# A change to a kernel

A Trainium2 kernel in raw Bass. Each change is traced through the code before it is run; then its result is given, and at the end why.

## The inputs

From the reference program:

~~~python
kernel_name = 'mk_cond_seq_d1_seqx_r4_31f89e'
~~~

The reference program's inputs, by name, type and shape:

~~~text
x: float32 [8, 512, 256]
cond_2048: float32 [8, 512]
mask_BxSx1_fk1: float32 [8, 512, 1]
L0_cond_ln_w: float32 [256]
L0_cond_ln_b: float32 [256]
L0_cond_Wq: float32 [256, 256]
L0_cond_bq: float32 [256]
L0_cond_Wk: float32 [256, 256]
L0_cond_bk: float32 [256]
L0_cond_Wv: float32 [256, 256]
L0_cond_bv: float32 [256]
L0_cond_W_emb: float32 [512, 512]
L0_cond_b_emb: float32 [512]
L0_cond_ln2_w: float32 [256]
L0_cond_ln2_b: float32 [256]
L0_cond_W_out: float32 [256, 256]
L0_cond_b_out: float32 [256]
~~~

## The kernel

This version passes the check below.

~~~python
from contextlib import ExitStack
import concourse.bass as bass
from concourse import mybir
ALU = mybir.AluOpType
ACT = mybir.ActivationFunctionType
AX = mybir.AxisListType
F32 = mybir.dt.float32
F32R = mybir.dt.float32r
I32 = mybir.dt.int32
P = 128
HEADS = 8
EPS = 1e-5
MASKED = -1000000.0
LOWEST = -3.0e38
RSQRT_MAGIC = 0x5F3759DF
NEWTON = 3
NEWTON_OPS = 4
def block(nc, x, cond, mask, ln_w, ln_b, Wq, bq, Wk, bk, Wv, bv, W_emb, b_emb, ln2_w, ln2_b, W_out, b_out, out):
    B, S, D = x.shape
    TE = cond.shape[1]
    T = S // P
    C = D // P
    DH = D // HEADS
    HC = P // DH
    KE = TE // P
    ME = 2 * D // P
    assert T == 4 and C == 2 and DH == 32 and B >= 4
    x_rows = x.rearrange("b (p t) d -> b p (t d)", t=T)
    out_rows = out.rearrange("b (p t) d -> b p (t d)", t=T)
    mask_rows = mask.rearrange("b s o -> b (s o)")
    with ExitStack() as ctx:
        def sb(name, shape, dt=F32):
            return ctx.enter_context(nc.sbuf_tensor(name, shape, dt))
        def sem(name):
            return ctx.enter_context(nc.semaphore(name))
        bank = [ctx.enter_context(nc.psum_tensor(f"bank{n}", [P, 512], F32)) for n in range(8)]
        K_BANKS = [0, 1]
        QV_BANKS = [2, 3, 4, 5]
        KT_BANKS = [0, 1]
        YT_BANKS = [6, 7]
        QT_BANKS = [2, 3]
        ATT_BANK = 0
        XT_BANKS = [4, 5]
        O_BANKS = [0, 1]
        Y_BANKS = [2, 3, 6, 7]
        COLS_BANK, EMB_T_BANK, EMB_BANK, BIAS_ROW_BANK, BIAS_COL_BANK = 0, 1, 7, 6, 2
        ident = sb("ident", [P, P])
        head_block = sb("head_block", [P, HC, DH])
        ones = sb("ones", [P, P], F32R)
        wk_raw, wk_s = sb("wk_raw", [P, C, D]), sb("wk_s", [P, C, D])
        wk_hi, wk_lo = sb("wk_hi", [P, C, D], F32R), sb("wk_lo", [P, C, D], F32R)
        wqv_raw, wqv_s = sb("wqv_raw", [P, C, 2 * D]), sb("wqv_s", [P, C, 2 * D])
        wqv_hi, wqv_lo = sb("wqv_hi", [P, C, 2 * D], F32R), sb("wqv_lo", [P, C, 2 * D], F32R)
        wo_raw = sb("wo_raw", [P, C, D])
        wo_hi, wo_lo = sb("wo_hi", [P, C, D], F32R), sb("wo_lo", [P, C, D], F32R)
        vectors = [("ln_w", ln_w, C), ("ln_b", ln_b, C), ("bk", bk, C), ("ln2_w", ln2_w, C), ("ln2_b", ln2_b, C),
                   ("b_emb", b_emb, ME)]
        VR = sum(rows for _, _, rows in vectors)
        vec_rows, vec_cols = sb("vec_rows", [VR, P]), sb("vec_cols", [P, VR])
        col, at = {}, 0
        for name, _, rows in vectors:
            col[name] = vec_cols[:, at:at + rows]
            at += rows
        ln_w_col, ln_b_col, bk_in, ln2_w_col, ln2_b_col, b_emb_col = (
            col[name] for name in ("ln_w", "ln_b", "bk", "ln2_w", "ln2_b", "b_emb"))
        bk_col = sb("bk_col", [P, C])
        bqv_in = sb("bqv_in", [1, 2 * D])
        bqv_row = sb("bqv_row", [1, 2 * D])
        bqv_parts = sb("bqv_parts", [P, 2 * D], F32R)
        bo_all = sb("bo_all", [P, D])
        w_emb = sb("w_emb", [P, KE, 2 * D])
        cond_sb, cond_tanh, cond_silu2 = sb("cond_sb", [B, TE]), sb("cond_tanh", [B, TE]), sb("cond_silu2", [B, TE])
        cond_T = sb("cond_T", [P, KE, B])
        emb_T = sb("emb_T", [P, ME, B])
        half_gain, half_shift = sb("half_gain", [P, C, B]), sb("half_shift", [P, C, B])
        mod_scale, mod_shift = sb("mod_scale", [P, C, B]), sb("mod_shift", [P, C, B])
        mask_col = sb("mask_col", [P, B, T])
        x_all = sb("x_all", [P, B, T, D])
        mask_raw, mask_add = sb("mask_raw", [P, S]), sb("mask_add", [P, T, P])
        stats1, mv1, var1, rstd1, newt1 = (sb("stats1", [P, T, 6]), sb("mv1", [P, T, 2]), sb("var1", [P, T]),
                                           sb("rstd1", [P, T]), sb("newt1", [P, T]))
        stats2, mv2, var2, rstd2, newt2 = (sb("stats2", [P, T, 6]), sb("mv2", [P, T, 2]), sb("var2", [P, T]),
                                           sb("rstd2", [P, T]), sb("newt2", [P, T]))
        bits1, bits2 = sb("bits1", [P, T], I32), sb("bits2", [P, T], I32)
        xhat = sb("xhat", [P, T, D])
        xT_hi, xT_lo = sb("xT_hi", [P, C, S], F32R), sb("xT_lo", [P, C, S], F32R)
        k_exp = sb("k_exp", [P, C, S])
        k_max, k_shift, k_bias, k_sum, k_rsum = (sb("k_max", [P, C]), sb("k_shift", [P, C]), sb("k_bias", [P, C]),
                                                 sb("k_sum", [P, C]), sb("k_rsum", [P, C]))
        k_sb, v_sb = sb("k_sb", [P, T, D]), sb("v_sb", [P, T, D])
        q_max = sb("q_max", [P, T, HEADS])
        q_exp = sb("q_exp", [P, T, D])
        qT = sb("qT", [P, C, S])
        att = sb("att", [P, C, P + HC])
        q_rsum = sb("q_rsum", [P, T, HEADS])
        y_sb = sb("y_sb", [P, T, D])
        mean_rstd, y_bias = sb("mean_rstd", [P, T]), sb("y_bias", [P, T])
        h_full, h_tanh = sb("h_full", [P, C, S]), sb("h_tanh", [P, C, S])
        h_hi, h_lo = sb("h_hi", [P, C, S], F32R), sb("h_lo", [P, C, S], F32R)
        x_in, mask_in, stored = sem("x_in"), sem("mask_in"), sem("stored")
        cond_in, wk_in, wqv_in, wo_in, rows_in, bias_rows_in, emb_in, maskcol_in, bo_in = (
            sem("cond_in"), sem("wk_in"), sem("wqv_in"), sem("wo_in"), sem("rows_in"), sem("bias_rows_in"), sem("emb_in"),
            sem("maskcol_in"), sem("bo_in"))
        ident_zero, ident_ready, consts_ready = sem("ident_zero"), sem("ident_ready"), sem("consts_ready")
        cols_mm, cols_ready = sem("cols_mm"), sem("cols_ready")
        w_scaled, w_hi_ready, w_lo_ready = sem("w_scaled"), sem("w_hi_ready"), sem("w_lo_ready")
        bias_mm, bias_step, bias_ready = sem("bias_mm"), sem("bias_step"), sem("bias_ready")
        cond_tanh_ready, cond_silu_ready, cond_T_mm, cond_T_ready, emb_mm, emb_step, mod_ready = (
            sem("cond_tanh_ready"), sem("cond_silu_ready"), sem("cond_T_mm"), sem("cond_T_ready"), sem("emb_mm"),
            sem("emb_step"), sem("mod_ready"))
        xT_mm, k_mm, qv_mm, kT_mm, qT_mm, att_mm, y_mm, yT_mm, o_mm = (
            sem("xT_mm"), sem("k_mm"), sem("qv_mm"), sem("kT_mm"), sem("qT_mm"), sem("att_mm"), sem("y_mm"),
            sem("yT_mm"), sem("o_mm"))
        ln1_step, seed1, xhat_ready, xT_lo_ready = sem("ln1_step"), sem("seed1"), sem("xhat_ready"), sem("xT_lo_ready")
        k_masked, k_step, k_bias_ready = sem("k_masked"), sem("k_step"), sem("k_bias_ready")
        q_max_ready, q_shifted = sem("q_max_ready"), sem("q_shifted")
        rsum_ready, att_ready = sem("rsum_ready"), sem("att_ready")
        y_rsum_ready, y_ready, ln2_step, seed2 = sem("y_rsum_ready"), sem("y_ready"), sem("ln2_step"), sem("seed2")
        h_ready, out_ready = sem("h_ready"), sem("out_ready")
        xT_hi_ready, k_exp_ready, q_exp_ready, v_ready, k_ready, qT_ready, tanh_ready, h_hi_ready = (
            sem("xT_hi_ready"), sem("k_exp_ready"), sem("q_exp_ready"), sem("v_ready"), sem("k_ready"),
            sem("qT_ready"), sem("tanh_ready"), sem("h_hi_ready"))
        mask_ready, newton1_step, rstd1_ready, newton2_step, rstd2_ready, yhat_ready, h_lo_ready, x_biased = (
            sem("mask_ready"), sem("newton1_step"), sem("rstd1_ready"), sem("newton2_step"), sem("rstd2_ready"),
            sem("yhat_ready"), sem("h_lo_ready"), sem("x_biased"))
        mean_rstd_ready, y_bias_ready = sem("mean_rstd_ready"), sem("y_bias_ready")
        passed = sem("passed")
        program = ctx.enter_context(nc.Block())
        def await_then(eng, semaphore, value):
            eng.wait_ge(semaphore, value)
            eng.sem_inc(passed, 1)
        @program.sync
        def _(sp):
            def load_x(n):
                sp.dma_start(x_all[:, bass.ds(n, 1)].rearrange("p a t d -> p (a t d)"),
                             x_rows[bass.ds(n, 1)].rearrange("a p n -> (a p) n")).then_inc(x_in, 16)
            def load_mask(n):
                sp.dma_start(mask_raw[:], mask_rows[bass.ds(n, 1)].broadcast_to([P, S])).then_inc(mask_in, 16)
            def store(n):
                sp.wait_ge(out_ready, n * C + C)
                sp.dma_start(out_rows[bass.ds(n, 1)].rearrange("a p n -> (a p) n"),
                             x_all[:, bass.ds(n, 1)].rearrange("p a t d -> p (a t d)")).then_inc(stored, 16)
            load_x(0)
            sp.dma_start(wk_raw[:], Wk.rearrange("(c p) n -> p c n", p=P)).then_inc(wk_in, 16)
            sp.dma_start(wqv_raw[:, :, 0:D], Wq.rearrange("(c p) n -> p c n", p=P)).then_inc(wqv_in, 16)
            sp.dma_start(wqv_raw[:, :, D:2 * D], Wv.rearrange("(c p) n -> p c n", p=P)).then_inc(wqv_in, 16)
            load_mask(0)
            sp.dma_start(wo_raw[:], W_out.rearrange("(c p) n -> p c n", p=P)).then_inc(wo_in, 16)
            with sp.Fori(1, B) as n:
                sp.wait_ge(x_in, n * 16)
                load_x(n)
            for n in (1, 2):
                sp.wait_ge(mask_ready, n)
                load_mask(n)
            with sp.Fori(3, B) as n:
                sp.wait_ge(mask_ready, n)
                load_mask(n)
                store(n - 3)
            for n in range(B - 3, B - 1):
                store(n)
            for b in range(2):
                sp.wait_ge(out_ready, C * (B - 1) + b + 1)
                tiles = slice(b * T // 2, (b + 1) * T // 2)
                sp.dma_start(out_rows[B - 1][:, tiles.start * D:tiles.stop * D],
                             x_all[:, B - 1, tiles].rearrange("p t d -> p (t d)")).then_inc(stored, 16)
            sp.wait_ge(stored, 16 * (B + 1))
        @program.tensor
        def _(pe):
            def split_product(out_ap, stationary, moving, last=None):
                for c in range(C):
                    s_hi, s_lo = stationary(c)
                    m_hi, m_lo = moving(c)
                    nc.tensor.matmul(out_ap, lhsT=s_hi, rhs=m_hi, start=c == 0, stop=False)
                    nc.tensor.matmul(out_ap, lhsT=s_hi, rhs=m_lo, start=False, stop=False)
                    ins = nc.tensor.matmul(out_ap, lhsT=s_lo, rhs=m_hi, start=False, stop=c == C - 1 and last is None)
                if last is not None:
                    ins = nc.tensor.matmul(out_ap, lhsT=last[0], rhs=last[1], start=False, stop=True)
                return ins
            def tokens(t):
                return slice(t * P, (t + 1) * P)
            def channels(c):
                return slice(c * P, (c + 1) * P)
            def transpose_x(n):
                pe.wait_ge(xhat_ready, n * T + T)
                for c in range(C):
                    for t in range(T):
                        ins = nc.tensor.transpose(bank[XT_BANKS[c]][:, tokens(t)], xhat[:, t, channels(c)], ident[:])
                    ins.then_inc(xT_mm, 1)
            def project_k(n):
                pe.wait_ge(xT_lo_ready, n * C + C)
                for m in range(C):
                    split_product(bank[K_BANKS[m]][:, :],
                                  lambda c: (wk_hi[:, c, channels(m)], wk_lo[:, c, channels(m)]),
                                  lambda c: (xT_hi[:, c, :], xT_lo[:, c, :])).then_inc(k_mm, 1)
            def project_qv(n, t, first):
                if not first and t < 2:
                    pe.wait_ge(y_ready, n * T - T + t + 1)
                split_product(bank[QV_BANKS[t]][:, :],
                              lambda c: (xT_hi[:, c, tokens(t)], xT_lo[:, c, tokens(t)]),
                              lambda c: (wqv_hi[:, c, :], wqv_lo[:, c, :]),
                              last=(ones[:], bqv_parts[:])).then_inc(qv_mm, 1)
            def transpose_k(n, out):
                if out:
                    pe.wait_ge(out_ready, n * C - C)
                pe.wait_ge(k_exp_ready, n * C + C)
                for t in range(T):
                    for c in range(C):
                        ins = nc.tensor.transpose(bank[KT_BANKS[t // 2]][:, (t % 2) * D + c * P:(t % 2) * D + (c + 1) * P],
                                                  k_exp[:, c, tokens(t)], ident[:])
                    if t % 2 == 1:
                        ins.then_inc(kT_mm, 1)
            def transpose_y(n):
                pe.wait_ge(yhat_ready, n * T + T)
                for c in range(C):
                    for t in range(T):
                        ins = nc.tensor.transpose(bank[YT_BANKS[c]][:, tokens(t)], y_sb[:, t, channels(c)], ident[:])
                    ins.then_inc(yT_mm, 1)
            def transpose_q(n):
                pe.wait_ge(q_exp_ready, n * T + T)
                pe.wait_ge(v_ready, n * T + 2)
                for c in range(C):
                    for t in range(T):
                        ins = nc.tensor.transpose(bank[QT_BANKS[c]][:, tokens(t)], q_exp[:, t, channels(c)], ident[:])
                    ins.then_inc(qT_mm, 1)
            def attend_k_v(n):
                pe.wait_ge(k_ready, n * 2 + 2)
                pe.wait_ge(v_ready, n * T + T)
                for c in range(C):
                    for t in range(T):
                        ins = nc.tensor.matmul(bank[ATT_BANK][:, channels(c)], lhsT=k_sb[:, t, channels(c)],
                                               rhs=v_sb[:, t, channels(c)], start=t == 0, stop=t == T - 1)
                ins.then_inc(att_mm, 1)
            def attend_q(n, first):
                pe.wait_ge(qT_ready, n * C + C)
                pe.wait_ge(att_ready, n * C + C)
                for t in range(T):
                    if t == 2 and not first:
                        pe.wait_ge(tanh_ready, n * C)
                    if t == 3 and first:
                        pe.wait_ge(emb_step, 1)
                    for c in range(C):
                        ins = nc.tensor.matmul(bank[Y_BANKS[t]][:, c * (P + HC):(c + 1) * (P + HC)],
                                               lhsT=qT[:, c, tokens(t)], rhs=att[:, c, :], start=True, stop=True)
                    ins.then_inc(y_mm, 1)
            def project_out(n, at_end=False):
                pe.wait_ge(h_lo_ready, n * C + C)
                if at_end:
                    pe.wait_ge(out_ready, n * C)
                else:
                    pe.wait_ge(k_masked, n * C + 3 * C)
                for t in range(T):
                    ins = split_product(bank[O_BANKS[t // 2]][:, (t % 2) * D:(t % 2 + 1) * D],
                                        lambda c: (h_hi[:, c, tokens(t)], h_lo[:, c, tokens(t)]),
                                        lambda c: (wo_hi[:, c, :], wo_lo[:, c, :]))
                    if t % 2 == 1:
                        ins.then_inc(o_mm, 1)
            def bias_products():
                pe.wait_ge(wqv_in, 32)
                for m in range(C):
                    for c in range(C):
                        nc.tensor.matmul(bank[BIAS_COL_BANK][:, m:m + 1], lhsT=wk_raw[:, c, channels(m)],
                                         rhs=ln_b_col[:, c:c + 1], start=c == 0, stop=c == C - 1)
                for c in range(C):
                    ins = nc.tensor.matmul(bank[BIAS_ROW_BANK][0:1, :], lhsT=ln_b_col[:, c:c + 1],
                                           rhs=wqv_raw[:, c, :], start=c == 0, stop=c == C - 1)
                ins.then_inc(bias_mm, 1)
            def embed():
                pe.wait_ge(cond_silu_ready, 1)
                for k in range(KE):
                    ins = nc.tensor.transpose(bank[EMB_T_BANK][:, k * B:(k + 1) * B], cond_silu2[:, k * P:(k + 1) * P],
                                              ident[0:B, 0:B])
                ins.then_inc(cond_T_mm, 1)
                pe.wait_ge(cond_T_ready, 1)
                pe.wait_ge(emb_in, 16)
                for m in range(ME):
                    for k in range(KE):
                        ins = nc.tensor.matmul(bank[EMB_BANK][:, m * B:(m + 1) * B], lhsT=w_emb[:, k, m * P:(m + 1) * P],
                                               rhs=cond_T[:, k, :], start=k == 0, stop=k == KE - 1)
                ins.then_inc(emb_mm, 1)
            def step(i, first=False, out=True, last=False):
                project_qv(i, 0, first)
                project_qv(i, 1, first)
                if out:
                    project_out(i - 2)
                project_qv(i, 2, first)
                project_qv(i, 3, first)
                transpose_k(i, out)
                if not first:
                    transpose_y(i - 1)
                transpose_q(i)
                attend_k_v(i)
                if not last:
                    transpose_x(i + 1)
                attend_q(i, first)
                if not last:
                    project_k(i + 1)
            pe.wait_ge(ident_ready, 1)
            pe.wait_ge(rows_in, 16 * len(vectors))
            nc.tensor.transpose(bank[COLS_BANK][:, 0:VR], vec_rows[:], ident[0:VR, 0:VR]).then_inc(cols_mm, 1)
            embed()
            transpose_x(0)
            pe.wait_ge(cols_ready, 1)
            bias_products()
            pe.wait_ge(w_lo_ready, 1)
            project_k(0)
            pe.wait_ge(w_lo_ready, 2)
            pe.wait_ge(bias_ready, 2)
            step(0, first=True, out=False)
            step(1, out=False)
            with pe.Fori(2, B - 1) as i:
                step(i)
            step(B - 1, last=True)
            project_out(B - 2, at_end=True)
            transpose_y(B - 1)
            project_out(B - 1, at_end=True)
        @program.vector
        def _(dve):
            def average(n, stats, mv, step_sem):
                await_then(dve, step_sem, n * 4 + 1)
                for t in range(T):
                    ins = nc.vector.bn_aggr(mv[:, t, :], stats[:, t, :])
                ins.then_inc(step_sem, 1)
            def add_eps(n, mv, var, step_sem):
                dve.wait_ge(step_sem, n * 4 + 2)
                nc.vector.tensor_scalar(var[:], mv[:, :, 1], EPS, None, ALU.add).then_inc(step_sem, 1)
            def halve_bits(n, var, bits, step_sem):
                dve.wait_ge(step_sem, n * 4 + 3)
                nc.vector.tensor_scalar(bits[:], var[:].bitcast(I32), 1, None, ALU.logical_shift_right).then_inc(step_sem, 1)
            def guess(n, bits, rstd, step_sem, seed_sem):
                dve.wait_ge(step_sem, n * 4 + 4)
                nc.vector.tensor_scalar(rstd[:].bitcast(I32), bits[:], -1.0, float(RSQRT_MAGIC), ALU.mult,
                                        ALU.add).then_inc(seed_sem, 1)
            def x_statistics(n):
                dve.wait_ge(x_in, n * 16 + 16)
                for t in range(T):
                    ins = nc.vector.bn_stats(stats1[:, t, :], x_all[:, bass.ds(n, 1), t, :].rearrange("p a d -> p (a d)"))
                ins.then_inc(ln1_step, 1)
            def x_stages(n):
                return [lambda: average(n, stats1, mv1, ln1_step), lambda: add_eps(n, mv1, var1, ln1_step),
                        lambda: halve_bits(n, var1, bits1, ln1_step), lambda: guess(n, bits1, rstd1, ln1_step, seed1)]
            def y_stages(n):
                return [lambda: average(n, stats2, mv2, ln2_step), lambda: add_eps(n, mv2, var2, ln2_step),
                        lambda: halve_bits(n, var2, bits2, ln2_step), lambda: guess(n, bits2, rstd2, ln2_step, seed2)]
            def normalise_x(n):
                dve.wait_ge(rstd1_ready, n + 1)
                for t in range(T):
                    nc.vector.tensor_scalar(xhat[:, t, :], x_all[:, bass.ds(n, 1), t, :].rearrange("p a d -> p (a d)"),
                                            mv1[:, t, 0:1], rstd1[:, t:t + 1], ALU.subtract, ALU.mult).then_inc(xhat_ready, 1)
            def rest_of_xT(n):
                for c in range(C):
                    dve.wait_ge(xT_hi_ready, n * C + c + 1)
                    nc.vector.tensor_tensor(xT_lo[:, c, :], bank[XT_BANKS[c]][:, :], xT_hi[:, c, :].bitcast(F32),
                                            ALU.subtract).then_inc(xT_lo_ready, 1)
            def mask_k(n, c):
                dve.wait_ge(mask_ready, n + 1)
                await_then(dve, k_mm, n * C + c + 1)
                nc.vector.tensor_tensor_reduce(k_exp[:, c, :], bank[K_BANKS[c]][:, :],
                                               mask_add[:].rearrange("p t s -> p (t s)"), 1.0, LOWEST,
                                               ALU.add, ALU.max, k_max[:, c:c + 1]).then_inc(k_masked, 1)
            def shift_k(n):
                dve.wait_ge(k_masked, n * C + C)
                nc.vector.tensor_tensor(k_shift[:], k_max[:], bk_col[:], ALU.add).then_inc(k_step, 1)
            def bias_k(n):
                dve.wait_ge(k_step, n + 1)
                nc.vector.tensor_tensor(k_bias[:], bk_col[:], k_shift[:], ALU.subtract).then_inc(k_bias_ready, 1)
            def shift_q(n, t):
                q = bank[QV_BANKS[t]][:, 0:D].rearrange("p (h d) -> p h d", h=HEADS)
                dve.wait_ge(qv_mm, n * T + t + 1)
                nc.vector.tensor_reduce(q_max[:, t, :], q, AX.X, ALU.max).then_inc(q_max_ready, 1)
                dve.wait_ge(q_max_ready, n * T + t + 1)
                nc.vector.tensor_tensor(q_exp[:, t, :].rearrange("p (h d) -> p h d", h=HEADS), q,
                                        q_max[:, t, :].unsqueeze(2).to_broadcast([P, HEADS, DH]),
                                        ALU.subtract).then_inc(q_shifted, 1)
            def normalise_att(n):
                dve.wait_ge(k_exp_ready, n * C + C)
                nc.vector.reciprocal(k_rsum[:], k_sum[:]).then_inc(rsum_ready, 1)
                dve.wait_ge(rsum_ready, n + 1)
                dve.wait_ge(att_mm, n + 1)
                for c in range(C):
                    nc.vector.scalar_tensor_tensor(out=att[:, c, 0:P], in0=bank[ATT_BANK][:, c * P:(c + 1) * P],
                                                   scalar=k_rsum[:, c:c + 1], in1=head_block[:].rearrange("p h d -> p (h d)"),
                                                   op0=ALU.mult, op1=ALU.mult).then_inc(att_ready, 1)
            def normalise_y(n):
                for t in range(T):
                    y = bank[Y_BANKS[t]][:, 0:C * (P + HC)].rearrange("p (c n) -> p c n", c=C)
                    dve.wait_ge(y_mm, n * T + t + 1)
                    nc.vector.reciprocal(q_rsum[:, t, :].rearrange("p (c h) -> p c h", c=C), y[:, :, P:P + HC]).then_inc(y_rsum_ready, 1)
                    dve.wait_ge(y_rsum_ready, n * T + t + 1)
                    nc.vector.tensor_tensor(y_sb[:, t, :].rearrange("p (c h d) -> p c h d", c=C, h=HC),
                                            y[:, :, 0:P].rearrange("p c (h d) -> p c h d", h=HC),
                                            q_rsum[:, t, :].rearrange("p (c h) -> p c h", c=C).unsqueeze(3).to_broadcast([P, C, HC, DH]),
                                            ALU.mult).then_inc(y_ready, 1)
            def y_statistics(n):
                for t in range(T):
                    dve.wait_ge(y_ready, n * T + t + 1)
                    ins = nc.vector.bn_stats(stats2[:, t, :], y_sb[:, t, :])
                ins.then_inc(ln2_step, 1)
            def gate_h(n, c):
                dve.wait_ge(tanh_ready, n * C + c + 1)
                nc.vector.scalar_tensor_tensor(out=h_full[:, c, :], in0=h_tanh[:, c, :], scalar=1.0, in1=h_full[:, c, :],
                                               op0=ALU.add, op1=ALU.mult).then_inc(h_ready, 1)
            def add_out(n, b):
                dve.wait_ge(x_biased, n + 1)
                dve.wait_ge(o_mm, n * 2 + b + 1)
                rows = x_all[:, bass.ds(n, 1), 2 * b:2 * b + 2, :].rearrange("p a t d -> p (a t d)")
                nc.vector.tensor_tensor(rows, bank[O_BANKS[b]][:, :], rows, ALU.add).then_inc(out_ready, 1)
            def rest_of_weights(lo, full, hi, order):
                dve.wait_ge(w_hi_ready, order)
                nc.vector.tensor_tensor(lo[:], full[:], hi[:].bitcast(F32), ALU.subtract).then_inc(w_lo_ready, 1)
            def scale_weights():
                dve.wait_ge(cols_mm, 1)
                nc.vector.tensor_copy(vec_cols[:], bank[COLS_BANK][:, 0:VR]).then_inc(cols_ready, 1)
                dve.wait_ge(cols_ready, 1)
                dve.wait_ge(wk_in, 16)
                for c in range(C):
                    ins = nc.vector.tensor_scalar(wk_s[:, c, :], wk_raw[:, c, :], ln_w_col[:, c:c + 1], None, ALU.mult)
                ins.then_inc(w_scaled, 1)
                dve.wait_ge(wqv_in, 32)
                for c in range(C):
                    ins = nc.vector.tensor_scalar(wqv_s[:, c, :], wqv_raw[:, c, :], ln_w_col[:, c:c + 1], None, ALU.mult)
                ins.then_inc(w_scaled, 1)
            def biases():
                dve.wait_ge(bias_mm, 1)
                dve.wait_ge(bias_rows_in, 32)
                dve.wait_ge(consts_ready, 1)
                nc.vector.tensor_tensor(bk_col[:], bank[BIAS_COL_BANK][:, 0:C], bk_in[:], ALU.add).then_inc(bias_ready, 1)
                nc.vector.tensor_tensor(bqv_row[:], bank[BIAS_ROW_BANK][0:1, :], bqv_in[:], ALU.add).then_inc(bias_step, 1)
                dve.wait_ge(bias_step, 1)
                nc.vector.tensor_copy(bqv_parts[0:1, :], bqv_row[:]).then_inc(bias_step, 1)
                dve.wait_ge(bias_step, 2)
                nc.vector.tensor_tensor(bqv_parts[32:33, :], bqv_row[:], bqv_parts[0:1, :].bitcast(F32),
                                        ALU.subtract).then_inc(bias_ready, 1)
            def silu_cond():
                dve.wait_ge(cond_tanh_ready, 1)
                nc.vector.scalar_tensor_tensor(out=cond_silu2[:], in0=cond_tanh[:], scalar=1.0, in1=cond_sb[:],
                                               op0=ALU.add, op1=ALU.mult).then_inc(cond_silu_ready, 1)
            def copy_cond_T():
                dve.wait_ge(cond_T_mm, 1)
                nc.vector.tensor_copy(cond_T[:].rearrange("p k b -> p (k b)"), bank[EMB_T_BANK][:, 0:KE * B]).then_inc(cond_T_ready, 1)
            def modulation():
                dve.wait_ge(emb_mm, 1)
                for m in range(ME):
                    ins = nc.vector.tensor_scalar(emb_T[:, m, :], bank[EMB_BANK][:, m * B:(m + 1) * B], 0.5, b_emb_col[:, m:m + 1],
                                                  ALU.mult, ALU.add)
                ins.then_inc(emb_step, 1)
                dve.wait_ge(emb_step, 1)
                nc.vector.tensor_scalar(half_gain[:], emb_T[:, 0:C, :], 1.0, 0.5, ALU.add, ALU.mult)
                nc.vector.tensor_scalar(half_shift[:], emb_T[:, C:2 * C, :], 0.5, None, ALU.mult).then_inc(emb_step, 1)
                dve.wait_ge(emb_step, 2)
                for c in range(C):
                    nc.vector.tensor_scalar(mod_scale[:, c, :], half_gain[:, c, :], ln2_w_col[:, c:c + 1], None, ALU.mult)
                    ins = nc.vector.scalar_tensor_tensor(out=mod_shift[:, c, :], in0=half_gain[:, c, :], scalar=ln2_b_col[:, c:c + 1],
                                                         in1=half_shift[:, c, :], op0=ALU.mult, op1=ALU.add)
                ins.then_inc(mod_ready, 1)
            def step(i, first=False, out=True, stats=True, last=False):
                x_stage, y_stage = x_stages(i + 2), y_stages(i)
                shift_q(i, 0)
                shift_q(i, 1)
                if not last:
                    normalise_x(i + 1)
                if out:
                    add_out(i - 2, 0)
                    add_out(i - 2, 1)
                shift_q(i, 2)
                shift_q(i, 3)
                if stats:
                    x_statistics(i + 2)
                    x_stage[0]()
                if not first:
                    gate_h(i - 1, 0)
                if stats:
                    x_stage[1]()
                normalise_att(i)
                if stats:
                    x_stage[2]()
                if not first:
                    gate_h(i - 1, 1)
                if stats:
                    x_stage[3]()
                if not last:
                    rest_of_xT(i + 1)
                normalise_y(i)
                y_statistics(i)
                if not last:
                    mask_k(i + 1, 0)
                y_stage[0]()
                if not last:
                    mask_k(i + 1, 1)
                y_stage[1]()
                if not last:
                    shift_k(i + 1)
                y_stage[2]()
                if not last:
                    bias_k(i + 1)
                y_stage[3]()
            silu_cond()
            x_statistics(0)
            for stage in x_stages(0):
                stage()
            copy_cond_T()
            scale_weights()
            rest_of_weights(wk_lo, wk_s, wk_hi, 1)
            normalise_x(0)
            rest_of_weights(wqv_lo, wqv_s, wqv_hi, 2)
            rest_of_xT(0)
            biases()
            x_statistics(1)
            for stage in x_stages(1):
                stage()
            for c in range(C):
                mask_k(0, c)
            shift_k(0)
            bias_k(0)
            modulation()
            step(0, first=True, out=False)
            rest_of_weights(wo_lo, wo_raw, wo_hi, 3)
            step(1, out=False)
            with dve.Fori(2, B - 2) as i:
                step(i)
            step(B - 2, stats=False)
            step(B - 1, stats=False, last=True)
            for b in range(2):
                add_out(B - 2, b)
            for c in range(C):
                gate_h(B - 1, c)
            for b in range(2):
                add_out(B - 1, b)
        @program.scalar
        def _(act):
            def split_hi_x(n):
                for c in range(C):
                    act.wait_ge(xT_mm, n * C + c + 1)
                    nc.scalar.activation(xT_hi[:, c, :], bank[XT_BANKS[c]][:, :], ACT.Copy).then_inc(xT_hi_ready, 1)
            def exp_k(n):
                act.wait_ge(k_bias_ready, n + 1)
                for c in range(C):
                    nc.scalar.activation(k_exp[:, c, :], k_exp[:, c, :], ACT.Exp, bias=k_bias[:, c:c + 1],
                                         accum_out=k_sum[:, c:c + 1]).then_inc(k_exp_ready, 1)
            def exp_q_and_mask_v(n, t):
                act.wait_ge(q_shifted, n * T + t + 1)
                nc.scalar.activation(q_exp[:, t, :], q_exp[:, t, :], ACT.Exp).then_inc(q_exp_ready, 1)
                nc.scalar.activation(v_sb[:, t, :], bank[QV_BANKS[t]][:, D:2 * D], ACT.Copy,
                                     scale=mask_col[:, bass.ds(n, 1), t:t + 1].rearrange("p a t -> p (a t)")).then_inc(v_ready, 1)
            def normalise_y(n):
                act.wait_ge(y_bias_ready, n + 1)
                for t in range(T):
                    nc.scalar.activation(y_sb[:, t, :], y_sb[:, t, :], ACT.Identity, scale=rstd2[:, t:t + 1],
                                         bias=y_bias[:, t:t + 1]).then_inc(yhat_ready, 1)
            def copy_k(n):
                for b in range(2):
                    act.wait_ge(kT_mm, n * 2 + b + 1)
                    nc.scalar.activation(k_sb[:, 2 * b:2 * b + 2, :].rearrange("p t d -> p (t d)"), bank[KT_BANKS[b]][:, :],
                                         ACT.Copy).then_inc(k_ready, 1)
            def copy_qT(n):
                for c in range(C):
                    act.wait_ge(qT_mm, n * C + c + 1)
                    nc.scalar.activation(qT[:, c, :], bank[QT_BANKS[c]][:, :], ACT.Copy).then_inc(qT_ready, 1)
            def modulate(n, c):
                scale = mod_scale[:, c, bass.ds(n, 1)]
                shift = mod_shift[:, c, bass.ds(n, 1)]
                act.wait_ge(yT_mm, n * C + c + 1)
                nc.scalar.activation(h_full[:, c, :], bank[YT_BANKS[c]][:, :], ACT.Identity, scale=scale, bias=shift)
                nc.scalar.activation(h_tanh[:, c, :], bank[YT_BANKS[c]][:, :], ACT.Tanh, scale=scale, bias=shift).then_inc(tanh_ready, 1)
            def split_hi_h(n):
                for c in range(C):
                    act.wait_ge(h_ready, n * C + c + 1)
                    nc.scalar.activation(h_hi[:, c, :], h_full[:, c, :], ACT.Copy).then_inc(h_hi_ready, 1)
            def step(i, first=False, last=False):
                exp_q_and_mask_v(i, 0)
                exp_q_and_mask_v(i, 1)
                if not first:
                    normalise_y(i - 1)
                exp_q_and_mask_v(i, 2)
                exp_q_and_mask_v(i, 3)
                copy_k(i)
                if not first:
                    modulate(i - 1, 0)
                copy_qT(i)
                if not first:
                    modulate(i - 1, 1)
                if not last:
                    split_hi_x(i + 1)
                if not first:
                    split_hi_h(i - 1)
                if not last:
                    exp_k(i + 1)
            act.dma_start(cond_sb[:], cond).then_inc(cond_in, 16)
            row = 0
            for _, vector, rows in vectors:
                act.dma_start(vec_rows[row:row + rows, :], vector.rearrange("(c p) -> c p", p=P)).then_inc(rows_in, 16)
                row += rows
            act.dma_start(bqv_in[:, 0:D], bq.rearrange("(a d) -> a d", a=1)).then_inc(bias_rows_in, 16)
            act.dma_start(bqv_in[:, D:2 * D], bv.rearrange("(a d) -> a d", a=1)).then_inc(bias_rows_in, 16)
            act.dma_start(w_emb[:], W_emb.rearrange("(k p) n -> p k n", p=P)).then_inc(emb_in, 16)
            act.dma_start(mask_col[:], mask.rearrange("b (p t) o -> p b (t o)", t=T)).then_inc(maskcol_in, 16)
            act.dma_start(bo_all[:], b_out.rearrange("(a d) -> a d", a=1).broadcast_to([P, D])).then_inc(bo_in, 16)
            act.wait_ge(cond_in, 16)
            nc.scalar.activation(cond_tanh[:], cond_sb[:], ACT.Tanh, scale=0.5).then_inc(cond_tanh_ready, 1)
            act.wait_ge(w_scaled, 1)
            nc.scalar.activation(wk_hi[:], wk_s[:], ACT.Copy).then_inc(w_hi_ready, 1)
            act.wait_ge(w_scaled, 2)
            nc.scalar.activation(wqv_hi[:], wqv_s[:], ACT.Copy).then_inc(w_hi_ready, 1)
            split_hi_x(0)
            act.wait_ge(wo_in, 16)
            nc.scalar.activation(wo_hi[:], wo_raw[:], ACT.Copy).then_inc(w_hi_ready, 1)
            act.wait_ge(maskcol_in, 16)
            exp_k(0)
            step(0, first=True)
            act.wait_ge(mod_ready, 1)
            with act.Fori(1, B - 1) as i:
                step(i)
            step(B - 1, last=True)
            normalise_y(B - 1)
            for c in range(C):
                modulate(B - 1, c)
            split_hi_h(B - 1)
        @program.gpsimd
        def _(pool):
            def prepare_mask(n, again=True):
                pool.wait_ge(mask_in, n * 16 + 16)
                if again:
                    await_then(pool, k_masked, n * C)
                nc.gpsimd.tensor_scalar(mask_add[:], mask_raw[:].rearrange("p (s t) -> p t s", t=T), -1.0, -MASKED,
                                        ALU.add, ALU.mult).then_inc(mask_ready, 1)
            def newton(n, var, rstd, work, seed_sem, step_sem, ready_sem):
                steps = NEWTON * NEWTON_OPS - 1
                pool.wait_ge(seed_sem, n + 1)
                for s in range(NEWTON):
                    at = s * NEWTON_OPS
                    if s:
                        pool.wait_ge(step_sem, n * steps + at)
                    nc.gpsimd.tensor_tensor(work[:], rstd[:], rstd[:], ALU.mult).then_inc(step_sem, 1)
                    pool.wait_ge(step_sem, n * steps + at + 1)
                    nc.gpsimd.tensor_tensor(work[:], work[:], var[:], ALU.mult).then_inc(step_sem, 1)
                    await_then(pool, step_sem, n * steps + at + 2)
                    nc.gpsimd.tensor_scalar(work[:], work[:], -0.5, 1.5, ALU.mult, ALU.add).then_inc(step_sem, 1)
                    pool.wait_ge(step_sem, n * steps + at + 3)
                    ins = nc.gpsimd.tensor_tensor(rstd[:], rstd[:], work[:], ALU.mult)
                    ins.then_inc(step_sem if s < NEWTON - 1 else ready_sem, 1)
            def newton_x(n):
                newton(n, var1, rstd1, newt1, seed1, newton1_step, rstd1_ready)
            def newton_y(n):
                newton(n, var2, rstd2, newt2, seed2, newton2_step, rstd2_ready)
                pool.wait_ge(rstd2_ready, n + 1)
                nc.gpsimd.tensor_tensor(mean_rstd[:], mv2[:, :, 0], rstd2[:], ALU.mult).then_inc(mean_rstd_ready, 1)
                await_then(pool, mean_rstd_ready, n + 1)
                nc.gpsimd.tensor_scalar(y_bias[:], mean_rstd[:], -1.0, None, ALU.mult).then_inc(y_bias_ready, 1)
            def bias_x(n):
                pool.wait_ge(xhat_ready, n * T + T)
                rows = x_all[:, bass.ds(n, 1), :, :].rearrange("p a t d -> p (a t) d")
                nc.gpsimd.tensor_tensor(rows, rows, bo_all[:].unsqueeze(1).to_broadcast([P, T, D]), ALU.add).then_inc(x_biased, 1)
            def rest_of_h(n):
                for c in range(C):
                    pool.wait_ge(h_hi_ready, n * C + c + 1)
                    nc.gpsimd.tensor_tensor(h_lo[:, c, :], h_full[:, c, :], h_hi[:, c, :].bitcast(F32),
                                            ALU.subtract).then_inc(h_lo_ready, 1)
            def step(i, first=False, stats=True, last=False):
                if not last:
                    prepare_mask(i + 1)
                    bias_x(i + 1)
                if stats:
                    newton_x(i + 2)
                if not first:
                    rest_of_h(i - 1)
                newton_y(i)
            nc.gpsimd.memset(ident[:], 0.0).then_inc(ident_zero, 1)
            pool.wait_ge(ident_zero, 1)
            nc.gpsimd.affine_select(out=ident[:], in_=ident[:], compare_op=ALU.not_equal, fill=1.0, base=0,
                                    pattern=[[-1, P]], channel_multiplier=1).then_inc(ident_ready, 1)
            nc.gpsimd.memset(ones[:].bitcast(F32), 1.0)
            nc.gpsimd.memset(bqv_parts[:].bitcast(F32), 0.0)
            nc.gpsimd.memset(head_block[:], 0.0)
            nc.gpsimd.memset(att[:], 0.0).then_inc(ident_zero, 1)
            pool.wait_ge(ident_zero, 2)
            for h in range(HC):
                nc.gpsimd.memset(head_block[h * DH:(h + 1) * DH, h, :], 1.0)
                ins = nc.gpsimd.memset(att[h * DH:(h + 1) * DH, :, P + h:P + h + 1], 1.0)
            ins.then_inc(consts_ready, 1)
            pool.wait_ge(consts_ready, 1)
            newton_x(0)
            prepare_mask(0, again=False)
            pool.wait_ge(bo_in, 16)
            bias_x(0)
            newton_x(1)
            step(0, first=True)
            with pool.Fori(1, B - 2) as i:
                step(i)
            step(B - 2, stats=False)
            step(B - 1, stats=False, last=True)
            rest_of_h(B - 1)
_INS = ["x", "cond_2048", "mask_BxSx1_fk1", "L0_cond_ln_w", "L0_cond_ln_b", "L0_cond_Wq", "L0_cond_bq", "L0_cond_Wk",
        "L0_cond_bk", "L0_cond_Wv", "L0_cond_bv", "L0_cond_W_emb", "L0_cond_b_emb", "L0_cond_ln2_w", "L0_cond_ln2_b",
        "L0_cond_W_out", "L0_cond_b_out"]
def kernel(**inputs):
    import numpy as np
    import concourse.bacc as bacc
    from concourse.bass_utils import run_bass_kernel_spmd
    nc = bacc.Bacc("TRN2", target_bir_lowering=False, num_devices=1)
    arrays, args = {}, []
    for name in _INS:
        a = np.ascontiguousarray(inputs[name])
        arrays[f"in_{name}"] = a
        args.append(nc.dram_tensor(f"in_{name}", a.shape, mybir.dt.from_np(a.dtype), kind="ExternalInput").ap())
    shape = np.asarray(inputs["x"]).shape
    out = nc.dram_tensor("out", shape, F32, kind="ExternalOutput").ap()
    block(nc, *args, out)
    r = run_bass_kernel_spmd(nc, [arrays], core_ids=[0])
    return r.results[0]["out"]
~~~

## The check

Each version is built for the chip and then run in the instruction-level simulator with its race detector on. The run must end, and the outputs must be finite and agree with the reference within bounds. A version can fail by a data race, a semaphore race, a deadlock, NaN or inf, wrong values, a read of memory that it has not written, or a refusal by the build. The simulator fills memory that was never written with NaN and refuses most reads of bytes that still belong to an earlier tile.

## Change 1, to the kernel above

~~~diff
--- before.py
+++ after.py
@@ -42,8 +42,9 @@
         ATT_BANK = 0
         XT_BANKS = [4, 5]
         O_BANKS = [0, 1]
-        Y_BANKS = [2, 3, 6, 7]
-        COLS_BANK, EMB_T_BANK, EMB_BANK, BIAS_ROW_BANK, BIAS_COL_BANK = 0, 1, 7, 6, 2
+        Y_BANKS = [1, 2, 3, 6]
+        COLS_BANK, BIAS_ROW_BANK, BIAS_COL_BANK = 0, 1, 2
+        EMB_T_BANK, EMB_BANK = 6, 7
         ident = sb("ident", [P, P])
         head_block = sb("head_block", [P, HC, DH])
         ones = sb("ones", [P, P], F32R)
@@ -141,12 +142,23 @@
                 sp.dma_start(out_rows[bass.ds(n, 1)].rearrange("a p n -> (a p) n"),
                              x_all[:, bass.ds(n, 1)].rearrange("p a t d -> p (a t d)")).then_inc(stored, 16)
             load_x(0)
+            row = 0
+            for _, vector, rows in vectors:
+                sp.dma_start(vec_rows[row:row + rows, :], vector.rearrange("(c p) -> c p", p=P)).then_inc(rows_in, 16)
+                row += rows
             sp.dma_start(wk_raw[:], Wk.rearrange("(c p) n -> p c n", p=P)).then_inc(wk_in, 16)
             sp.dma_start(wqv_raw[:, :, 0:D], Wq.rearrange("(c p) n -> p c n", p=P)).then_inc(wqv_in, 16)
             sp.dma_start(wqv_raw[:, :, D:2 * D], Wv.rearrange("(c p) n -> p c n", p=P)).then_inc(wqv_in, 16)
+            sp.dma_start(bqv_in[:, 0:D], bq.rearrange("(a d) -> a d", a=1)).then_inc(bias_rows_in, 16)
+            sp.dma_start(bqv_in[:, D:2 * D], bv.rearrange("(a d) -> a d", a=1)).then_inc(bias_rows_in, 16)
             load_mask(0)
+            sp.dma_start(mask_col[:], mask.rearrange("b (p t) o -> p b (t o)", t=T)).then_inc(maskcol_in, 16)
+            sp.dma_start(bo_all[:], b_out.rearrange("(a d) -> a d", a=1).broadcast_to([P, D])).then_inc(bo_in, 16)
+            sp.wait_ge(x_in, 16)
+            load_x(1)
+            sp.dma_start(w_emb[:], W_emb.rearrange("(k p) n -> p k n", p=P)).then_inc(emb_in, 16)
             sp.dma_start(wo_raw[:], W_out.rearrange("(c p) n -> p c n", p=P)).then_inc(wo_in, 16)
-            with sp.Fori(1, B) as n:
+            with sp.Fori(2, B) as n:
                 sp.wait_ge(x_in, n * 16)
                 load_x(n)
             for n in (1, 2):
@@ -186,15 +198,17 @@
                     for t in range(T):
                         ins = nc.tensor.transpose(bank[XT_BANKS[c]][:, tokens(t)], xhat[:, t, channels(c)], ident[:])
                     ins.then_inc(xT_mm, 1)
-            def project_k(n):
+            def project_k(n, first=False):
                 pe.wait_ge(xT_lo_ready, n * C + C)
                 for m in range(C):
+                    if m == 1 and not first:
+                        pe.wait_ge(y_ready, n * T - T + 1)
                     split_product(bank[K_BANKS[m]][:, :],
                                   lambda c: (wk_hi[:, c, channels(m)], wk_lo[:, c, channels(m)]),
                                   lambda c: (xT_hi[:, c, :], xT_lo[:, c, :])).then_inc(k_mm, 1)
             def project_qv(n, t, first):
                 if not first and t < 2:
-                    pe.wait_ge(y_ready, n * T - T + t + 1)
+                    pe.wait_ge(y_ready, n * T - T + t + 2)
                 split_product(bank[QV_BANKS[t]][:, :],
                               lambda c: (xT_hi[:, c, tokens(t)], xT_lo[:, c, tokens(t)]),
                               lambda c: (wqv_hi[:, c, :], wqv_lo[:, c, :]),
@@ -234,8 +248,8 @@
                 pe.wait_ge(qT_ready, n * C + C)
                 pe.wait_ge(att_ready, n * C + C)
                 for t in range(T):
-                    if t == 2 and not first:
-                        pe.wait_ge(tanh_ready, n * C)
+                    if t == 3 and not first:
+                        pe.wait_ge(tanh_ready, n * C - C + 1)
                     if t == 3 and first:
                         pe.wait_ge(emb_step, 1)
                     for c in range(C):
@@ -285,7 +299,9 @@
                 project_qv(i, 2, first)
                 project_qv(i, 3, first)
                 transpose_k(i, out)
-                if not first:
+                if first:
+                    embed()
+                else:
                     transpose_y(i - 1)
                 transpose_q(i)
                 attend_k_v(i)
@@ -297,12 +313,11 @@
             pe.wait_ge(ident_ready, 1)
             pe.wait_ge(rows_in, 16 * len(vectors))
             nc.tensor.transpose(bank[COLS_BANK][:, 0:VR], vec_rows[:], ident[0:VR, 0:VR]).then_inc(cols_mm, 1)
-            embed()
-            transpose_x(0)
             pe.wait_ge(cols_ready, 1)
             bias_products()
+            transpose_x(0)
             pe.wait_ge(w_lo_ready, 1)
-            project_k(0)
+            project_k(0, first=True)
             pe.wait_ge(w_lo_ready, 2)
             pe.wait_ge(bias_ready, 2)
             step(0, first=True, out=False)
@@ -466,6 +481,9 @@
                 if stats:
                     x_statistics(i + 2)
                     x_stage[0]()
+                if first:
+                    copy_cond_T()
+                    modulation()
                 if not first:
                     gate_h(i - 1, 0)
                 if stats:
@@ -473,13 +491,13 @@
                 normalise_att(i)
                 if stats:
                     x_stage[2]()
+                if not last:
+                    rest_of_xT(i + 1)
+                if stats:
+                    x_stage[3]()
+                normalise_y(i)
                 if not first:
                     gate_h(i - 1, 1)
-                if stats:
-                    x_stage[3]()
-                if not last:
-                    rest_of_xT(i + 1)
-                normalise_y(i)
                 y_statistics(i)
                 if not last:
                     mask_k(i + 1, 0)
@@ -493,17 +511,16 @@
                 if not last:
                     bias_k(i + 1)
                 y_stage[3]()
-            silu_cond()
             x_statistics(0)
             for stage in x_stages(0):
                 stage()
-            copy_cond_T()
+            silu_cond()
             scale_weights()
             rest_of_weights(wk_lo, wk_s, wk_hi, 1)
+            rest_of_weights(wqv_lo, wqv_s, wqv_hi, 2)
             normalise_x(0)
-            rest_of_weights(wqv_lo, wqv_s, wqv_hi, 2)
+            biases()
             rest_of_xT(0)
-            biases()
             x_statistics(1)
             for stage in x_stages(1):
                 stage()
@@ -511,7 +528,6 @@
                 mask_k(0, c)
             shift_k(0)
             bias_k(0)
-            modulation()
             step(0, first=True, out=False)
             rest_of_weights(wo_lo, wo_raw, wo_hi, 3)
             step(1, out=False)
@@ -576,24 +592,14 @@
                 if not first:
                     modulate(i - 1, 0)
                 copy_qT(i)
+                if not last:
+                    split_hi_x(i + 1)
                 if not first:
                     modulate(i - 1, 1)
-                if not last:
-                    split_hi_x(i + 1)
-                if not first:
                     split_hi_h(i - 1)
                 if not last:
                     exp_k(i + 1)
             act.dma_start(cond_sb[:], cond).then_inc(cond_in, 16)
-            row = 0
-            for _, vector, rows in vectors:
-                act.dma_start(vec_rows[row:row + rows, :], vector.rearrange("(c p) -> c p", p=P)).then_inc(rows_in, 16)
-                row += rows
-            act.dma_start(bqv_in[:, 0:D], bq.rearrange("(a d) -> a d", a=1)).then_inc(bias_rows_in, 16)
-            act.dma_start(bqv_in[:, D:2 * D], bv.rearrange("(a d) -> a d", a=1)).then_inc(bias_rows_in, 16)
-            act.dma_start(w_emb[:], W_emb.rearrange("(k p) n -> p k n", p=P)).then_inc(emb_in, 16)
-            act.dma_start(mask_col[:], mask.rearrange("b (p t) o -> p b (t o)", t=T)).then_inc(maskcol_in, 16)
-            act.dma_start(bo_all[:], b_out.rearrange("(a d) -> a d", a=1).broadcast_to([P, D])).then_inc(bo_in, 16)
             act.wait_ge(cond_in, 16)
             nc.scalar.activation(cond_tanh[:], cond_sb[:], ACT.Tanh, scale=0.5).then_inc(cond_tanh_ready, 1)
             act.wait_ge(w_scaled, 1)
~~~

### Trace

1. Inventory, in diff order.
 - Banks: Y_BANKS becomes 1, 2, 3, 6; BIAS_ROW moves from 6 to 1, EMB_T from 1 to 6; COLS 0, BIAS_COL 2 and EMB 7 stay.
 - SP takes over the loads of vec_rows, bqv_in, mask_col, bo_all and w_emb; load_x(1) is unrolled and the Fori starts at 2.
 - project_k gains a y_ready wait for m == 1; project_qv waits for t + 2.
 - attend_q waits on tanh_ready n*C-C+1 at t == 3.
 - embed() moves into PE step 0; the PE prologue runs bias_products() before transpose_x(0).
 - DVE: copy_cond_T and modulation move into step 0; gate_h(i-1, 1) goes after normalise_y(i); silu_cond, rest_of_weights and biases are reordered in the prologue.
 - ACT: split_hi_x goes before modulate(i-1, 1); its five groups of loads go away.

2. Y banks. Bank 1 at t=0 last held transpose_k's b=1 half. `pe.wait_ge(k_ready, n * 2 + 2)` in attend_k_v covers ACT's read. Banks 2 and 3 held QT, and `pe.wait_ge(qT_ready, n * C + C)` covers both. Bank 6 held YT c=0 of block i-1. modulate(i-1, 0) takes tanh_ready to (i-1)*2+1, for i=1 the value 1, and n*C-C+1 = 1. The count matches, and the Tanh read comes last of the two.

3. Reuse after Y. For i=1, project_qv t=0 writes bank 2, which was Y tile 1 of block 0. That needs y_ready 2, and 4-4+0+2 = 2. t=1 writes bank 3 and waits for 3. project_k(1) with m=1 writes bank 1 and waits for y_ready 4-4+1 = 1. m=0 writes bank 0, covered by att_ready in attend_q. A middle trip, i=5: qv t=0 waits for 18 = 4*4+2, correct.

4. End of the run: project_out(B-2) writes bank 1 after attend_q(B-1) filled it with tile 0. Is DVE's read done? It waits for h_lo_ready (B-2)*2+2, which needs Pool, then ACT's h_hi, then h_ready from gate_h(B-2, 1). That gate now sits behind normalise_y(B-1) on DVE's strict FIFO, so the read precedes it.

5. Bank 7 (YT c=1) is no longer guarded in attend_q. transpose_y(i) waits for yhat_ready, produced after ACT's split_hi_h(i-1). That waited for h_ready from gate_h(i-1, 1), which itself waited for modulate(i-1, 1). Ordered.

6. y_sb: normalise_y(i) overwrites what transpose_y(i-1) reads, and DVE no longer waits for the full tanh count first. y_mm(i) comes from matmuls after those transposes on PE, and the Trainium skill's TensorE page states that matmuls complete in program order. Closed.

7. Embed in step 0. Bank 6 and bank 7 are free then: the bias row now lives in bank 1. embed waits for cond_silu_ready and emb_in 16; DVE's copy_cond_T waits for cond_T_mm; modulation waits for emb_mm. PE reaches embed after transpose_k(0), which needs only k_exp_ready 2, and qv tiles were issued before. DVE reaches copy_cond_T after shift_q(0, 3), normalise_x(1) and x_statistics(2). No cycle. attend_q(0) t=3 waits for emb_step 1, after both emb banks were read. ACT waits for mod_ready after its step 0, which modulation supplies.

8. Prologue bank reuse. project_k(0) writes bank 1, read by the bqv_row add. DVE waits for `bias_step` 1 before it goes on to rest_of_xT(0), whose xT_lo_ready 2 PE awaits. Bank 0: cols_ready was awaited. Bank 2: bias_ready 2 is awaited before step 0. These hold.

9. Prologue deadlock? DVE's biases waits for bias_mm; PE's bias_products now runs before transpose_x(0), needing only cols_ready and wqv_in. rest_of_xT(0) follows biases. ACT reaches split_hi_x(0) after w_scaled 2. Everything proceeds.

10. Prologue operands of bias_products. It reads `lhsT=wk_raw[:, c, channels(m)]`, written by SP's DMA with `.then_inc(wk_in, 16)`. Its own wait is `pe.wait_ge(wqv_in, 32)`. Who orders PE after wk_in? Before the change, transpose_x(0) stood in front with `pe.wait_ge(xhat_ready, n * T + T)`. normalise_x(0) on DVE came after scale_weights, with its `dve.wait_ge(wk_in, 16)`, so xhat_ready 4 carried wk_in to PE.

11. After the change PE's waits before that read are ident_ready 1, rows_in 96, cols_ready 1 and wqv_in 32. cols_ready is incremented by the tensor_copy that precedes `dve.wait_ge(wk_in, 16)`, so it carries nothing of wk_in. What DVE awaited earlier is x_in, ln1_step, cond_tanh_ready and cols_mm; ACT's chain before cond_tanh is only cond_in. rows_in belongs to other DMAs. No path reaches wk_in.

12. Does wqv_in 32 imply it, since the Wk load was issued first on SP? The Trainium skill's DMA page says that completion is not FIFO per issuing engine and that only the completion semaphore orders data. Issue order on SP gives no edge from Wk's write to PE's read. The access is unordered: DMA write of wk_raw against matmul read of wk_raw.

13. Other moved reads: wqv_raw has its 32, bqv_in its bias_rows_in 32, mask_col maskcol_in, bo_all bo_in, w_emb emb_in. load_x(1) follows `sp.wait_ge(x_in, 16)`, and the Fori at n=2 waits for 32, so x_in stays unambiguous.

14. Weighing: banks, counts and progress all close. The one open place is wk_raw in bias_products, missing its order on every schedule, since no wait supplies it; a race detector would report it even if the data happened to land in time. Forecast: a data race on wk_raw in the prologue. The doubt is only whether the detector takes DMAs of one queue as ordered.

Verdict before the run: it fails with a data race (chance of passing: 12 in 100).

### Result

The version passed the check.

## Why change 1 passed

A near version failed with a semaphore race:

~~~text
SemaphoreRace: SP (I-67) increments semaphore 100:x_in from 16 to 32 and is not ordered after DVE (I-732)'s wait for it >= 16, which can be met by SP (I-52) (incremented it to 16) and also by this update: on hardware the wait may pass after either.
~~~

From that version to this one (the hunks that bear on the fault; 6 others are left out):

~~~diff
--- before.py
+++ after.py
@@ -155,4 +155,5 @@
             sp.dma_start(mask_col[:], mask.rearrange("b (p t) o -> p b (t o)", t=T)).then_inc(maskcol_in, 16)
             sp.dma_start(bo_all[:], b_out.rearrange("(a d) -> a d", a=1).broadcast_to([P, D])).then_inc(bo_in, 16)
+            sp.wait_ge(x_in, 16)
             load_x(1)
             sp.dma_start(w_emb[:], W_emb.rearrange("(k p) n -> p k n", p=P)).then_inc(emb_in, 16)
~~~

The most exposed place is `bias_products()`, now ahead of `transpose_x(0)`. It reads `wk_raw` behind `pe.wait_ge(wqv_in, 32)`, with no wait on `wk_in`. The Trainium skill's DMA page states that each engine's semaphore increment is a strongly ordered write, landing only after every earlier write from that engine. Wk, Wq and Wv go out in that order on SP, each with 128 partitions as slowest dimension, so each uses 16 engines. Two loads of 16 make 32 the complete count: every engine has posted for both and has landed its Wk share. The order therefore holds by that page. That the checker models it this way is likely; its pass does not show the reason.

The near version's run shows what `sp.wait_ge(x_in, 16)` prevents. Without it `load_x(1)` (likely I-67) may post while `load_x(0)` (likely I-52) is unfinished, so `dve.wait_ge(x_in, n * 16 + 16)` at n = 0 can pass on a mixture. With it, x_in is 16 before the second load is issued.

The Y banks close too: `y_ready` at `n * T - T + t + 2` frees banks 2 and 3, `n * T - T + 1` frees bank 1, and `tanh_ready` at `n * C - C + 1` frees bank 6.

On a chip. No chip run of this version is shown, and a pass in the simulator leaves that open.

The trace in hindsight. Step 12 is wrong: "Issue order on SP gives no edge from Wk's write to PE's read." It took from the DMA page that completion is not FIFO per issuing engine and dropped the rule beside it, the strongly ordered increment. The page's counterexample is a later DMA on one engine after an earlier one on 16; the engine count of these loads was never worked out. The printed `"(c p) n -> p c n"` with p=128 gives 16 for all three, and 32 is the whole count. Step 14's "missing its order on every schedule" falls with it, though the doubt it recorded was the right one. Steps 10 and 11 list the explicit waits correctly.

Step 13 did close the near version's fault, with `sp.wait_ge(x_in, 16)`. Steps 2 to 8 hold. Step 9 checked progress only in the prologue. The steady state also proceeds: ACT runs `split_hi_x(i + 1)` before `modulate(i - 1, 1)`, while DVE runs `rest_of_xT(i + 1)` and `normalise_y(i)` before `gate_h(i - 1, 1)`.

To carry over. When a moved read keeps only a later DMA's semaphore, work out each DMA's engine set and whether the awaited value is the full count: with the same engines (here 16) in the same queue order it covers the earlier write, with increments posted from fewer engines than the earlier write used it does not cover all of it. For a partial count shared by two loads in flight, a wait before the second is issued is one cure, and a semaphore for each load is another.
